# A change to a kernel

A Trainium2 kernel in raw Bass. Each change is traced through the code before it is run; then its result is given, and at the end why.

## The inputs

From the reference program:

~~~python
kernel_name = 'mk_conv_seq_d1_conv_nhwc768_1b4fcf'
_drawn_inputs = setup_inputs
def setup_inputs(seed: int = 0):
    np.random.seed(seed)
    _w = jnp.asarray
    def _rec_inputs():
        import jax
        import jax.numpy as jnp
        _gk = jax.random.key(seed)
        x = -4.65e-05 + 0.9999 * jax.random.normal(jax.random.fold_in(_gk, 1), (4, 128, 128, 768), jnp.float32)
        return x
    x = _rec_inputs()
    def _L0_conv_setup():
        import jax, jax.numpy as jnp
        import numpy as np
        HIDDEN = 768
        NUM_BLOCKS = 8
        BLOCK = HIDDEN // NUM_BLOCKS
        FACTOR = 1
        LAMBDA = 0.01
        SCALE = 0.02
        def _softshrink(v, lam):
            return jnp.sign(v) * jnp.maximum(jnp.abs(v) - lam, 0.0)
        key = jax.random.key(seed)
        k0, k1, k2, k3, k4 = jax.random.split(key, 5)
        B, H, W, C = (4, 128, 128, HIDDEN)
        x = jax.random.normal(k0, (B, H, W, C), dtype=jnp.float32)
        w1 = SCALE * jax.random.normal(k1, (2, NUM_BLOCKS, BLOCK, BLOCK * FACTOR), dtype=jnp.float32)
        b1 = SCALE * jax.random.normal(k2, (2, NUM_BLOCKS, BLOCK * FACTOR), dtype=jnp.float32)
        w2 = SCALE * jax.random.normal(k3, (2, NUM_BLOCKS, BLOCK * FACTOR, BLOCK), dtype=jnp.float32)
        b2 = SCALE * jax.random.normal(k4, (2, NUM_BLOCKS, BLOCK), dtype=jnp.float32)
        return {'x': x, 'w1': w1, 'b1': b1, 'w2': w2, 'b2': b2}
    _L0_conv_all = _L0_conv_setup()
    _L0_conv_in = {k: v for k, v in _L0_conv_all.items() if k in ('w1', 'b1', 'w2', 'b2', )}
    del _L0_conv_all
    return {
        "x": x,
        "L0_conv_w1": _L0_conv_in["w1"],
        "L0_conv_b1": _L0_conv_in["b1"],
        "L0_conv_w2": _L0_conv_in["w2"],
        "L0_conv_b2": _L0_conv_in["b2"],
    }
def setup_inputs(seed=0):
    import zlib
    import numpy as np
    out = dict(_drawn_inputs(seed))
    spreads = {}
    factors = {'L0_conv_b1': 8.0}
    for name, (base, spread) in spreads.items():
        noise = np.random.default_rng([zlib.crc32(name.encode()), seed]).standard_normal(out[name].shape)
        drawn = base * np.exp(spread * noise) if base else spread * noise
        out[name] = jnp.asarray(drawn.astype(out[name].dtype))
    for name, factor in factors.items():
        out[name] = (out[name] * factor).astype(out[name].dtype)
    return out
~~~

## The kernel

This version passes the check below.

~~~python
from contextlib import ExitStack
import numpy as np
import concourse.bass as bass
from concourse import mybir
F32 = mybir.dt.float32
F32R = mybir.dt.float32r
ALU = mybir.AluOpType
ACT = mybir.ActivationFunctionType
IMAGES, SIZE, HIDDEN, BLOCKS = 4, 128, 768, 8
BLOCK = HIDDEN // BLOCKS
UNITS = IMAGES * BLOCKS
HALF = SIZE // 2
LAMBDA = 0.01
FW_EVEN, FW_ODD, FH, IH, FLIP_RE, FLIP_IM, IW_COS, IW_SIN = (slice(SIZE * i, SIZE * (i + 1)) for i in range(8))
STEPS = [(0, HALF)] + [(k, k + 1) for k in range(1, HALF - 1, 2)] + [(HALF - 1,)]
NS = len(STEPS)
FLIP_AT = 6
A_SLOTS = 4
NA = SIZE // A_SLOTS
CHUNK = 4
NQ = BLOCK // CHUNK
RING = 3
LAG = RING - 1
F_SLOTS = [(0, HALF + 1), (HALF + 1, SIZE)]
FQ = len(F_SLOTS)
NF = NQ * FQ
PIECES = [(1, 16), (17, 32), (33, 48), (49, HALF - 1)]
ROWS = [[(0, 17), (112, 128)], [(17, 33), (96, 112)], [(33, 49), (80, 96)], [(49, 80)]]
NP = len(PIECES)
FOLD_ROWS = 8
NFOLD = 2 * NP
NROWS = sum(map(len, ROWS))
A_ORDER = [g for i in range(NA // 2) for g in (i, NA - 1 - i)]
SEGMENTS = [(0, 0, BLOCK, 0, 0), (0, BLOCK, SIZE, 1, 0), (1, 0, HALF, 1, SIZE - BLOCK), (1, HALF, SIZE, 0, 0),
            (2, 0, BLOCK - HALF, 0, HALF), (2, BLOCK - HALF, SIZE, 1, 0)]
W2_COLUMNS = [0, 0, 2 * BLOCK, 4 * BLOCK, 6 * BLOCK, 6 * BLOCK]
NEGATED = [(BLOCK, SIZE, 0), (0, HALF, 2 * BLOCK), (BLOCK - HALF, HALF, 6 * BLOCK), (HALF, SIZE, 6 * BLOCK)]
def constants():
    k = np.arange(SIZE)
    cos = np.cos(2 * np.pi * np.outer(k, k) / SIZE)
    sin = np.sin(2 * np.pi * np.outer(k, k) / SIZE)
    kw = np.arange(1, HALF)
    even = np.zeros((SIZE, SIZE))
    even[:, 0], even[:, 1] = cos[:, 0], cos[:, HALF]
    even[:, 2::2], even[:, 3::2] = cos[:, kw], -sin[:, kw]
    odd = np.zeros((SIZE, SIZE))
    odd[:, 0:-2:2], odd[:, 1:-2:2] = sin[:, kw], cos[:, kw]
    odd[:, -2], odd[:, -1] = cos[:, 0], cos[:, HALF]
    fh = np.concatenate([cos[:HALF + 1], sin[HALF + 1:]])
    fh[[0, HALF]] /= 2
    ih = np.concatenate([cos[:, :HALF + 1], -sin[:, HALF + 1:]], axis=1)
    iw_cos, iw_sin = np.zeros((SIZE, SIZE)), np.zeros((SIZE, SIZE))
    iw_cos[0], iw_cos[1] = cos[0], cos[HALF]
    iw_sin[0], iw_sin[1] = -cos[0], -cos[HALF]
    iw_cos[2::2], iw_cos[3::2] = 2 * cos[kw], -2 * sin[kw]
    iw_sin[2::2], iw_sin[3::2] = -2 * sin[kw], -2 * cos[kw]
    flip = np.eye(SIZE)[(-k) % SIZE]
    scale = 1.0 / SIZE
    parts = [even * scale, odd * scale, fh, ih, (np.eye(SIZE) + flip) / 2, (np.eye(SIZE) - flip) / 2,
             iw_cos * scale, iw_sin * scale]
    return np.concatenate(parts, axis=1).astype(np.float32)
def fourier_mlp(nc, x, w1, b1, w2, b2, dft, out):
    with ExitStack() as ctx:
        def sb(name, shape, dtype=F32):
            return ctx.enter_context(nc.sbuf_tensor(name, shape, dtype))
        def sem(name):
            return ctx.enter_context(nc.semaphore(name))
        xs = [sb(f"x{i}", [SIZE, SIZE, BLOCK]) for i in range(2)]
        spectrum = sb("spectrum", [SIZE, (SIZE + 2) * SIZE])
        U = spectrum[:, :].rearrange("p (j s) -> p j s", s=SIZE)
        mixed = [sb(f"mixed{i}", [SIZE, 2, 2 * BLOCK]) for i in range(2)]
        hidden = [sb(f"hidden{i}", [SIZE, 3, SIZE]) for i in range(2)]
        biased = [sb(f"biased{i}", [SIZE, 4, BLOCK]) for i in range(2)]
        clipped = [sb(f"clipped{i}", [SIZE, 4, BLOCK]) for i in range(2)]
        real_kw = sb("real_kw", [SIZE, 4, BLOCK])
        sums_high, sums_low = (sb(f"sums_{x}", [SIZE, RING, SIZE, CHUNK], F32R) for x in ("high", "low"))
        doubled = sb("doubled", [SIZE, FOLD_ROWS, BLOCK])
        mats = sb("mats", [SIZE, 6 * SIZE])
        iw_high, iw_low = (sb(f"iw_{x}", [SIZE, 2, SIZE], F32R) for x in ("high", "low"))
        w1t = [sb(f"w1t{i}", [BLOCK, 3 * BLOCK]) for i in range(2)]
        w2t = [sb(f"w2t{i}", [SIZE, 8 * BLOCK]) for i in range(2)]
        b1t = [sb(f"b1t{i}", [SIZE, 3]) for i in range(2)]
        b2t = [sb(f"b2t{i}", [SIZE, 4, BLOCK]) for i in range(2)]
        psum = ctx.enter_context(nc.psum_tensor("psum", [SIZE, 8, 512], F32))
        def bank(i, p=SIZE, n=512):
            return psum[0:p, i, 0:n]
        def bank_a(g):
            return bank(4 + g % 4, BLOCK)
        def bank_b(s):
            return bank(s % 2, SIZE, 4 * BLOCK).rearrange("p (k y) -> p k y", k=2)
        def bank_c(s):
            return bank(2 + s % 2, SIZE, 3 * SIZE).rearrange("p (t y) -> p t y", t=3)
        def bank_d(s):
            return bank(4 + s % 2, SIZE, 4 * BLOCK)
        bank_flip = bank(6, SIZE, 2 * BLOCK).rearrange("p (k c) -> p k c", k=2)
        def bank_e(q):
            return bank(4 + q % 4).rearrange("p (c h) -> p h c", h=SIZE)
        def bank_f(q, j):
            lo, hi = F_SLOTS[j]
            return bank(FQ * (q % 2) + j, SIZE, (hi - lo) * CHUNK).rearrange("p (h c) -> p h c", c=CHUNK)
        x_loaded = [[sem(f"x_loaded{i}_{p}") for p in range(NP)] for i in range(2)]
        x_folded = [sem(f"x_folded{i}") for i in range(2)]
        x_stored = [sem(f"x_stored{i}") for i in range(2)]
        w_loaded = [sem(f"w_loaded{i}") for i in range(2)]
        W_LOADS = 1 + 3 * len(SEGMENTS) + 2
        mats_loaded, iw_loaded = sem("mats_loaded"), sem("iw_loaded")
        iw_split = sem("iw_split")
        padding_set = sem("padding_set")
        w_negated = sem("w_negated")
        u_zeroed = sem("u_zeroed")
        a_done, a_copied = sem("a_done"), sem("a_copied")
        b_done, b_copied = sem("b_done"), sem("b_copied")
        c_done, relu_done = sem("c_done"), sem("relu_done")
        d_done, bias_added, clip_done, shrunk = sem("d_done"), sem("bias_added"), sem("clip_done"), sem("shrunk")
        flip_done, flip_copied = sem("flip_done"), sem("flip_copied")
        e_done, high_copied, low_copied = sem("e_done"), sem("high_copied"), sem("low_copied")
        f_done, f_added = sem("f_done"), sem("f_added")
        pool_steps, dve_sums = sem("pool_steps"), sem("dve_sums")
        unfold_even, unfolded = sem("unfold_even"), sem("unfolded")
        block = ctx.enter_context(nc.Block())
        PAIRS = UNITS // 2
        PER_IMAGE = BLOCKS // 2
        def channels(m, par):
            return bass.ds((m % PER_IMAGE) * (2 * BLOCK) + par * BLOCK, BLOCK)
        def pixels(t, m, par):
            return t[m // PER_IMAGE].rearrange("h w c -> w h c")[:, :, channels(m, par)]
        def mirrored(t, lo, hi):
            return t[:, SIZE - hi:SIZE - lo + 1, :][:, ::-1, :]
        def tiles(s):
            return 3 if len(STEPS[s]) == 2 else 2
        @block.sync
        def _(sp):
            def load_x(m, par):
                src = pixels(x, m, par)
                for p, rows in enumerate(ROWS):
                    for lo, hi in rows:
                        sp.dma_start(xs[par][:, lo:hi, :], src[:, lo:hi, :]).then_inc(x_loaded[par][p], 16)
            def load_w(m, par):
                blk = (m % PER_IMAGE) * 2 + par
                def put(dst, src):
                    sp.dma_start(dst, src).then_inc(w_loaded[par], 16)
                put(w1t[par][:, BLOCK:].rearrange("p (r o) -> p r o", r=2), w1[:, blk].rearrange("r i o -> i r o"))
                for (tile, lo, hi, r, c), col in zip(SEGMENTS, W2_COLUMNS):
                    rows = slice(c, c + hi - lo)
                    for half in range(2):
                        put(w2t[par][lo:hi, col + half * BLOCK:col + (half + 1) * BLOCK], w2[half ^ r, blk, rows])
                    with nc.allow_non_contiguous_dma(reason="a bias on each partition"):
                        put(b1t[par][lo:hi, tile:tile + 1], b1[r, blk, rows].unsqueeze(1))
                for k in range(2):
                    put(b2t[par][:, 2 * k:2 * k + 2], b2[:, blk].partition_broadcast(SIZE))
            def store(m, par):
                dst = pixels(out, m, par)
                for i, rows in enumerate(ROWS):
                    sp.wait_ge(unfolded, (m * 2 + par) * NP + (i + 1))
                    for lo, hi in rows:
                        sp.dma_start(dst[:, lo:hi, :], xs[par][:, lo:hi, :]).then_inc(x_stored[par], 16)
            sp.dma_start(mats[:, :], dft[:, 0:6 * SIZE]).then_inc(mats_loaded, 16)
            sp.dma_start(biased[0][:, :, :].rearrange("p a b -> p (a b)")[:, 0:2 * SIZE],
                         dft[:, 6 * SIZE:]).then_inc(iw_loaded, 16)
            load_x(0, 0)
            load_w(0, 0)
            load_x(0, 1)
            load_w(0, 1)
            with sp.Fori(0, PAIRS - 1) as m:
                for par in range(2):
                    store(m, par)
                    sp.wait_ge(x_stored[par], (m + 1) * (16 * NROWS))
                    load_x(m + 1, par)
                    load_w(m + 1, par)
            for par in range(2):
                store(PAIRS - 1, par)
            for par in range(2):
                sp.wait_ge(x_stored[par], PAIRS * 16 * NROWS)
        @block.gpsimd
        def _(pool):
            def fold(m, par):
                t = xs[par]
                steps = (m * 2 + par - 1) * (2 * NFOLD)
                for i in range(NFOLD):
                    lo, hi = i * FOLD_ROWS + 1, min((i + 1) * FOLD_ROWS, HALF - 1)
                    if i % 2 == 0:
                        pool.wait_ge(x_loaded[par][i // 2], (m + 1) * (16 * len(ROWS[i // 2])))
                    up, down, twice = t[:, lo:hi + 1, :], mirrored(t, lo, hi), doubled[:, 0:hi + 1 - lo]
                    if i > 0:
                        pool.wait_ge(x_folded[par], m * NFOLD + i)
                    pool.tensor_tensor(twice, down, down, ALU.add).then_inc(pool_steps, 1)
                    pool.tensor_tensor(up, up, down, ALU.add).then_inc(pool_steps, 1)
                    ends = t[:, 0:1] if i == 0 else t[:, HALF:HALF + 1]
                    if i in (0, NFOLD - 1):
                        pool.tensor_tensor(ends, ends, ends, ALU.add)
                    pool.wait_ge(pool_steps, steps + 2 * (i + 1))
                    pool.tensor_tensor(down, up, twice, ALU.subtract).then_inc(x_folded[par], 1)
            fold(0, 1)
            with pool.Fori(1, PAIRS) as m:
                for par in range(2):
                    pool.wait_ge(x_folded[1 - par], (m + par) * NFOLD)
                    fold(m, par)
        @block.scalar
        def _(act):
            with act.Fori(0, PAIRS) as m:
                for par in range(2):
                    n = m * 2 + par
                    for i, g in enumerate(A_ORDER):
                        act.wait_ge(a_done, n * NA + (i + 1))
                        src = bank_a(i).rearrange("p (s j) -> p j s", s=A_SLOTS)
                        lo = g * A_SLOTS
                        if lo < HALF:
                            last = act.activation(U[0:BLOCK, 0:SIZE, lo:lo + A_SLOTS], src, ACT.Copy)
                        elif lo == HALF:
                            act.activation(U[0:BLOCK, 0:SIZE, lo:lo + 1], src[:, :, 0:1], ACT.Copy)
                            last = act.activation(U[0:BLOCK, 2:SIZE + 2, lo + 1:lo + A_SLOTS], src[:, :, 1:], ACT.Copy)
                        else:
                            last = act.activation(U[0:BLOCK, 2:SIZE + 2, lo:lo + A_SLOTS], src, ACT.Copy)
                        last.then_inc(a_copied, 1)
                    act.wait_ge(w_loaded[par], (m + 1) * W_LOADS * 16)
                    for s in range(NS + 1):
                        if s < NS:
                            k = len(STEPS[s])
                            act.wait_ge(b_done, n * NS + (s + 1))
                            act.activation(mixed[s % 2][:, 0:k], bank_b(s)[:, 0:k], ACT.Copy).then_inc(b_copied, 1)
                        if s > 0:
                            t = s - 1
                            act.wait_ge(c_done, n * NS + (t + 1))
                            for tile in range(tiles(t)):
                                last = act.activation(hidden[t % 2][:, tile], bank_c(t)[:, tile], ACT.Relu,
                                                      bias=b1t[par][:, tile:tile + 1])
                            last.then_inc(relu_done, 1)
                        if s == FLIP_AT + 1:
                            act.wait_ge(flip_done, n + 1)
                            act.activation(U[:, 0:2, 0:BLOCK], bank_flip, ACT.Copy).then_inc(flip_copied, 1)
                    for q in range(NQ):
                        act.wait_ge(e_done, n * NQ + (q + 1))
                        act.activation(sums_high[:, q % RING], bank_e(q), ACT.Copy).then_inc(high_copied, 1)
        @block.vector
        def _(dve):
            for t in w2t:
                dve.memset(t[HALF:SIZE, 2 * BLOCK:4 * BLOCK], 0.0).then_inc(padding_set, 1)
                dve.memset(t[0:HALF, 4 * BLOCK:6 * BLOCK], 0.0).then_inc(padding_set, 1)
            iw = biased[0][:, :, :].rearrange("p a b -> p (a b)")[:, 0:2 * SIZE].rearrange("p (a b) -> p a b", a=2)
            dve.wait_ge(iw_loaded, 16)
            dve.tensor_copy(iw_high[:, :, :], iw).then_inc(iw_split, 1)
            dve.wait_ge(iw_split, 1)
            dve.tensor_tensor(iw_low[:, :, :], iw, iw_high[:, :, :], ALU.subtract).then_inc(iw_split, 1)
            t = xs[0]
            for i, (lo, hi) in enumerate(PIECES):
                up, down = t[:, lo:hi + 1, :], mirrored(t, lo, hi)
                dve.wait_ge(x_loaded[0][i], 16 * len(ROWS[i]))
                dve.tensor_tensor(up, up, down, ALU.add).then_inc(dve_sums, 1)
                ends = t[:, 0:1] if i == 0 else t[:, HALF:HALF + 1]
                if i in (0, NP - 1):
                    dve.tensor_tensor(ends, ends, ends, ALU.add)
                dve.wait_ge(dve_sums, i + 1)
                dve.scalar_tensor_tensor(down, down, -2.0, up, op0=ALU.mult, op1=ALU.add).then_inc(x_folded[0], 2)
            with dve.Fori(0, PAIRS) as m:
                for par in range(2):
                    n = m * 2 + par
                    t = xs[par]
                    dve.memset(U[0:BLOCK, SIZE:SIZE + 2, 0:HALF + 1], 0.0).then_inc(u_zeroed, 1)
                    dve.memset(U[0:BLOCK, 0:2, HALF + 1:SIZE], 0.0).then_inc(u_zeroed, 1)
                    dve.wait_ge(w_loaded[par], (m + 1) * W_LOADS * 16)
                    w1_im = slice(0, BLOCK)
                    dve.tensor_scalar(w1t[par][:, w1_im], w1t[par][:, 2 * BLOCK:], -1.0, None,
                                      ALU.mult).then_inc(w_negated, 1)
                    for lo, hi, col in NEGATED:
                        part = w2t[par][lo:hi, col:col + BLOCK]
                        dve.tensor_scalar(part, part, -1.0, None, ALU.mult).then_inc(w_negated, 1)
                    for s, kws in enumerate(STEPS):
                        rows = 2 * len(kws)
                        v, c = biased[s % 2][:, 0:rows], clipped[s % 2][:, 0:rows]
                        dve.wait_ge(d_done, n * NS + (s + 1))
                        dve.tensor_tensor(v, bank_d(s).rearrange("p (k c) -> p k c", c=BLOCK)[:, 0:rows],
                                          b2t[par][:, 0:rows], ALU.add).then_inc(bias_added, 1)
                        dve.wait_ge(bias_added, n * NS + (s + 1))
                        dve.tensor_scalar(c, v, LAMBDA, -LAMBDA, ALU.min, ALU.max).then_inc(clip_done, 1)
                        dve.wait_ge(clip_done, n * NS + (s + 1))
                        dst = real_kw[:, :, :] if s == 0 else U[:, 2 * kws[0]:2 * kws[0] + rows, 0:BLOCK]
                        dve.tensor_tensor(dst, v, c, ALU.subtract).then_inc(shrunk, 1)
                    for q in range(NQ + LAG):
                        if q < NQ:
                            dve.wait_ge(high_copied, n * NQ + (q + 1))
                            dve.tensor_tensor(sums_low[:, q % RING], bank_e(q), sums_high[:, q % RING],
                                              ALU.subtract).then_inc(low_copied, 1)
                        if q >= LAG:
                            c = (q - LAG) * CHUNK
                            for j, (lo, hi) in enumerate(F_SLOTS):
                                dve.wait_ge(f_done, n * NF + ((q - LAG) * FQ + (j + 1)))
                                part = t[:, lo:hi, c:c + CHUNK]
                                dve.scalar_tensor_tensor(part, part, 0.5, bank_f(q - LAG, j), op0=ALU.mult,
                                                         op1=ALU.add).then_inc(f_added, 1)
                    dve.wait_ge(f_added, n * NF + NF)
                    for lo, hi in PIECES:
                        dve.tensor_tensor(t[:, lo:hi + 1, :], t[:, lo:hi + 1, :], mirrored(t, lo, hi),
                                          ALU.add).then_inc(unfold_even, 1)
                    for i, (lo, hi) in enumerate(PIECES):
                        dve.wait_ge(unfold_even, n * NP + (i + 1))
                        dve.scalar_tensor_tensor(mirrored(t, lo, hi), mirrored(t, lo, hi), -2.0, t[:, lo:hi + 1, :],
                                                 op0=ALU.mult, op1=ALU.add).then_inc(unfolded, 1)
        @block.tensor
        def _(pe):
            def mat(columns):
                return mats[:, columns]
            def stage_a(m, par, n):
                for at, g in enumerate(A_ORDER):
                    if at % (NA // NP) == 0:
                        pe.wait_ge(x_folded[par], m * NFOLD + 2 * (at // (NA // NP) + 1))
                    if at >= 4:
                        pe.wait_ge(a_copied, n * NA + (at - 3))
                    for i in range(A_SLOTS):
                        slot = g * A_SLOTS + i
                        last = pe.matmul(bank_a(at)[:, i * SIZE:(i + 1) * SIZE], xs[par][:, slot, :],
                                         mat(FW_EVEN if slot <= HALF else FW_ODD), start=True, stop=True)
                    last.then_inc(a_done, 1)
            def stage_b(par, n, s):
                if s == 0:
                    pe.wait_ge(w_negated, (n + 1) * (1 + len(NEGATED)))
                    pe.wait_ge(u_zeroed, n * 2 + 2)
                    pe.wait_ge(a_copied, n * NA + NA)
                    pe.wait_ge(f_added, n * NF)
                if s >= 2:
                    pe.wait_ge(b_copied, n * NS + (s - 1))
                for k, kw in enumerate(STEPS[s]):
                    re, im = (kw // HALF, SIZE + kw // HALF) if kw % HALF == 0 else (2 * kw, 2 * kw + 1)
                    pe.matmul(bank_b(s)[:, k], U[0:BLOCK, re], w1t[par][:, BLOCK:], start=True, stop=False)
                    last = pe.matmul(bank_b(s)[:, k], U[0:BLOCK, im], w1t[par][:, :2 * BLOCK], start=False, stop=True)
                last.then_inc(b_done, 1)
            def stage_c(n, s):
                pe.wait_ge(b_copied, n * NS + (s + 1))
                if s >= 2:
                    pe.wait_ge(relu_done, n * NS + (s - 1))
                flat = mixed[s % 2][:, :, :].rearrange("p k y -> p (k y)")
                for tile in range(tiles(s)):
                    last = pe.matmul(bank_c(s)[:, tile], flat[:, tile * SIZE:(tile + 1) * SIZE], mat(FH),
                                     start=True, stop=True)
                last.then_inc(c_done, 1)
            def stage_d(par, n, s):
                pe.wait_ge(relu_done, n * NS + (s + 1))
                if s >= 2:
                    pe.wait_ge(bias_added, n * NS + (s - 1))
                one, both = 2 * BLOCK, len(STEPS[s]) * 2 * BLOCK
                h, w, sums_d = hidden[s % 2], w2t[par], bank_d(s)
                pe.matmul(sums_d[:, 0:both], h[:, 1], w[:, one:one + both], start=True, stop=False)
                last = pe.matmul(sums_d[:, 0:one], h[:, 0], w[:, 0:one], start=False, stop=both == one)
                if both > one:
                    last = pe.matmul(sums_d[:, one:both], h[:, 2], w[:, 3 * one:], start=False, stop=True)
                last.then_inc(d_done, 1)
            def flip(n):
                pe.wait_ge(shrunk, n * NS + 1)
                pe.matmul(bank_flip, mat(FLIP_RE), real_kw[:, 0::2], start=True, stop=False)
                pe.matmul(bank_flip, mat(FLIP_IM), real_kw[:, 1::2], start=False, stop=True).then_inc(flip_done, 1)
            def stage_e(n, q):
                if q == 0:
                    pe.wait_ge(shrunk, n * NS + NS)
                    pe.wait_ge(flip_copied, n + 1)
                if q >= 4:
                    pe.wait_ge(low_copied, n * NQ + (q - 3))
                for i in range(CHUNK):
                    last = pe.matmul(bank_e(q)[:, :, i], U[:, 0:SIZE, q * CHUNK + i], mat(IH), start=True, stop=True)
                last.then_inc(e_done, 1)
            def stage_f(n, q):
                pe.wait_ge(low_copied, n * NQ + (q + 1))
                for j, (lo, hi) in enumerate(F_SLOTS):
                    if q >= 2:
                        pe.wait_ge(f_added, n * NF + ((q - 2) * FQ + (j + 1)))
                    high, low = sums_high[:, q % RING, lo:hi], sums_low[:, q % RING, lo:hi]
                    pe.matmul(bank_f(q, j), iw_high[:, j], high, start=True, stop=False)
                    pe.matmul(bank_f(q, j), iw_high[:, j], low, start=False, stop=False)
                    pe.matmul(bank_f(q, j), iw_low[:, j], high, start=False, stop=True).then_inc(f_done, 1)
            pe.wait_ge(iw_split, 2)
            pe.wait_ge(mats_loaded, 16)
            pe.wait_ge(padding_set, 2 * len(w2t))
            with pe.Fori(0, PAIRS) as m:
                for par in range(2):
                    n = m * 2 + par
                    stage_a(m, par, n)
                    for s in range(NS + 2):
                        if s < NS:
                            stage_b(par, n, s)
                        if 1 <= s <= NS:
                            stage_c(n, s - 1)
                        if s >= 2:
                            stage_d(par, n, s - 2)
                        if s == FLIP_AT:
                            flip(n)
                    for q in range(NQ + LAG):
                        if q < NQ:
                            stage_e(n, q)
                        if q >= LAG:
                            stage_f(n, q - LAG)
INPUTS = ["x", "L0_conv_w1", "L0_conv_b1", "L0_conv_w2", "L0_conv_b2"]
def kernel(**inputs):
    import concourse.bacc as bacc
    from concourse.bass_utils import run_bass_kernel_spmd
    nc = bacc.Bacc("TRN2", target_bir_lowering=False, num_devices=1)
    arrays = {name: np.ascontiguousarray(inputs[name]) for name in INPUTS}
    arrays["dft"] = constants()
    args = [nc.dram_tensor(name, a.shape, F32, kind="ExternalInput").ap() for name, a in arrays.items()]
    out = nc.dram_tensor("out", arrays["x"].shape, F32, kind="ExternalOutput").ap()
    fourier_mlp(nc, *args, out)
    result = run_bass_kernel_spmd(nc, [arrays], core_ids=[0])
    return result.results[0]["out"]
~~~

## The check

Each version is built for the chip and then run in the instruction-level simulator with its race detector on. The run must end, and the outputs must be finite and agree with the reference within bounds. A version can fail by a data race, a semaphore race, a deadlock, NaN or inf, wrong values, a read of memory that it has not written, or a refusal by the build. The simulator fills memory that was never written with NaN and refuses most reads of bytes that still belong to an earlier tile.

## Change 1, to the kernel above

~~~diff
--- before.py
+++ after.py
@@ -14,7 +14,6 @@
 FW_EVEN, FW_ODD, FH, IH, FLIP_RE, FLIP_IM, IW_COS, IW_SIN = (slice(SIZE * i, SIZE * (i + 1)) for i in range(8))
 STEPS = [(0, HALF)] + [(k, k + 1) for k in range(1, HALF - 1, 2)] + [(HALF - 1,)]
 NS = len(STEPS)
-FLIP_AT = 6
 A_SLOTS = 4
 NA = SIZE // A_SLOTS
 CHUNK = 4
@@ -33,8 +32,8 @@
 A_ORDER = [g for i in range(NA // 2) for g in (i, NA - 1 - i)]
 SEGMENTS = [(0, 0, BLOCK, 0, 0), (0, BLOCK, SIZE, 1, 0), (1, 0, HALF, 1, SIZE - BLOCK), (1, HALF, SIZE, 0, 0),
             (2, 0, BLOCK - HALF, 0, HALF), (2, BLOCK - HALF, SIZE, 1, 0)]
-W2_COLUMNS = [0, 0, 2 * BLOCK, 4 * BLOCK, 6 * BLOCK, 6 * BLOCK]
-NEGATED = [(BLOCK, SIZE, 0), (0, HALF, 2 * BLOCK), (BLOCK - HALF, HALF, 6 * BLOCK), (HALF, SIZE, 6 * BLOCK)]
+W2_COLUMNS = [tile * 2 * BLOCK for tile, *_ in SEGMENTS]
+NEGATED = [(BLOCK, SIZE, 0), (0, HALF, 2 * BLOCK), (BLOCK - HALF, HALF, 4 * BLOCK), (HALF, SIZE, 4 * BLOCK)]
 def constants():
     k = np.arange(SIZE)
     cos = np.cos(2 * np.pi * np.outer(k, k) / SIZE)
@@ -69,7 +68,9 @@
         spectrum = sb("spectrum", [SIZE, (SIZE + 2) * SIZE])
         U = spectrum[:, :].rearrange("p (j s) -> p j s", s=SIZE)
         mixed = [sb(f"mixed{i}", [SIZE, 2, 2 * BLOCK]) for i in range(2)]
-        hidden = [sb(f"hidden{i}", [SIZE, 3, SIZE]) for i in range(2)]
+        hidden = [sb(f"hidden{i}", [SIZE, 2, SIZE]) for i in range(2)]
+        hidden_high, hidden_low = ([sb(f"hidden_{x}{i}", [SIZE, SIZE], F32R) for i in range(2)] for x in ("high", "low"))
+        relu1 = [sb(f"relu1_{i}", [SIZE, SIZE]) for i in range(2)]
         biased = [sb(f"biased{i}", [SIZE, 4, BLOCK]) for i in range(2)]
         clipped = [sb(f"clipped{i}", [SIZE, 4, BLOCK]) for i in range(2)]
         real_kw = sb("real_kw", [SIZE, 4, BLOCK])
@@ -78,14 +79,16 @@
         mats = sb("mats", [SIZE, 6 * SIZE])
         iw_high, iw_low = (sb(f"iw_{x}", [SIZE, 2, SIZE], F32R) for x in ("high", "low"))
         w1t = [sb(f"w1t{i}", [BLOCK, 3 * BLOCK]) for i in range(2)]
-        w2t = [sb(f"w2t{i}", [SIZE, 8 * BLOCK]) for i in range(2)]
+        w2t = [sb(f"w2t{i}", [SIZE, 6 * BLOCK]) for i in range(2)]
+        w2_high, w2_low = (sb(f"w2_{x}", [SIZE, 4 * BLOCK], F32R) for x in ("high", "low"))
         b1t = [sb(f"b1t{i}", [SIZE, 3]) for i in range(2)]
-        b2t = [sb(f"b2t{i}", [SIZE, 4, BLOCK]) for i in range(2)]
+        b2t = [sb(f"b2t{i}", [SIZE, 2, BLOCK]) for i in range(2)]
         psum = ctx.enter_context(nc.psum_tensor("psum", [SIZE, 8, 512], F32))
         def bank(i, p=SIZE, n=512):
             return psum[0:p, i, 0:n]
-        def bank_a(g):
-            return bank(4 + g % 4, BLOCK)
+        AHEAD = 2
+        def bank_a(par, at):
+            return bank(2 + at if par == 1 and at < AHEAD else 4 + at % 4, BLOCK)
         def bank_b(s):
             return bank(s % 2, SIZE, 4 * BLOCK).rearrange("p (k y) -> p k y", k=2)
         def bank_c(s):
@@ -95,18 +98,20 @@
         bank_flip = bank(6, SIZE, 2 * BLOCK).rearrange("p (k c) -> p k c", k=2)
         def bank_e(q):
             return bank(4 + q % 4).rearrange("p (c h) -> p h c", h=SIZE)
-        def bank_f(q, j):
+        F_TURNS = [1, 2]
+        def bank_f(par, q, j):
             lo, hi = F_SLOTS[j]
-            return bank(FQ * (q % 2) + j, SIZE, (hi - lo) * CHUNK).rearrange("p (h c) -> p h c", c=CHUNK)
+            return bank(FQ * (q % F_TURNS[par]) + j, SIZE, (hi - lo) * CHUNK).rearrange("p (h c) -> p h c", c=CHUNK)
         x_loaded = [[sem(f"x_loaded{i}_{p}") for p in range(NP)] for i in range(2)]
         x_folded = [sem(f"x_folded{i}") for i in range(2)]
         x_stored = [sem(f"x_stored{i}") for i in range(2)]
         w_loaded = [sem(f"w_loaded{i}") for i in range(2)]
-        W_LOADS = 1 + 3 * len(SEGMENTS) + 2
+        W_LOADS = 1 + 3 * len(SEGMENTS) + 1
         mats_loaded, iw_loaded = sem("mats_loaded"), sem("iw_loaded")
         iw_split = sem("iw_split")
         padding_set = sem("padding_set")
-        w_negated = sem("w_negated")
+        w_negated, w2_split = sem("w_negated"), sem("w2_split")
+        relu1_done, low_done = sem("relu1_done"), sem("low_done")
         u_zeroed = sem("u_zeroed")
         a_done, a_copied = sem("a_done"), sem("a_copied")
         b_done, b_copied = sem("b_done"), sem("b_copied")
@@ -146,8 +151,7 @@
                         put(w2t[par][lo:hi, col + half * BLOCK:col + (half + 1) * BLOCK], w2[half ^ r, blk, rows])
                     with nc.allow_non_contiguous_dma(reason="a bias on each partition"):
                         put(b1t[par][lo:hi, tile:tile + 1], b1[r, blk, rows].unsqueeze(1))
-                for k in range(2):
-                    put(b2t[par][:, 2 * k:2 * k + 2], b2[:, blk].partition_broadcast(SIZE))
+                put(b2t[par][:, :, :], b2[:, blk].partition_broadcast(SIZE))
             def store(m, par):
                 dst = pixels(out, m, par)
                 for i, rows in enumerate(ROWS):
@@ -202,7 +206,7 @@
                     n = m * 2 + par
                     for i, g in enumerate(A_ORDER):
                         act.wait_ge(a_done, n * NA + (i + 1))
-                        src = bank_a(i).rearrange("p (s j) -> p j s", s=A_SLOTS)
+                        src = bank_a(par, i).rearrange("p (s j) -> p j s", s=A_SLOTS)
                         lo = g * A_SLOTS
                         if lo < HALF:
                             last = act.activation(U[0:BLOCK, 0:SIZE, lo:lo + A_SLOTS], src, ACT.Copy)
@@ -221,21 +225,21 @@
                         if s > 0:
                             t = s - 1
                             act.wait_ge(c_done, n * NS + (t + 1))
+                            parts = [hidden[t % 2][:, 0], hidden_high[t % 2][:, :], hidden[t % 2][:, 1]]
                             for tile in range(tiles(t)):
-                                last = act.activation(hidden[t % 2][:, tile], bank_c(t)[:, tile], ACT.Relu,
+                                last = act.activation(parts[tile], bank_c(t)[:, tile], ACT.Relu,
                                                       bias=b1t[par][:, tile:tile + 1])
                             last.then_inc(relu_done, 1)
-                        if s == FLIP_AT + 1:
-                            act.wait_ge(flip_done, n + 1)
-                            act.activation(U[:, 0:2, 0:BLOCK], bank_flip, ACT.Copy).then_inc(flip_copied, 1)
+                    act.wait_ge(flip_done, n + 1)
+                    act.activation(U[:, 0:2, 0:BLOCK], bank_flip, ACT.Copy).then_inc(flip_copied, 1)
                     for q in range(NQ):
                         act.wait_ge(e_done, n * NQ + (q + 1))
                         act.activation(sums_high[:, q % RING], bank_e(q), ACT.Copy).then_inc(high_copied, 1)
         @block.vector
         def _(dve):
-            for t in w2t:
-                dve.memset(t[HALF:SIZE, 2 * BLOCK:4 * BLOCK], 0.0).then_inc(padding_set, 1)
-                dve.memset(t[0:HALF, 4 * BLOCK:6 * BLOCK], 0.0).then_inc(padding_set, 1)
+            for t in (w2_high, w2_low):
+                dve.memset(t[HALF:SIZE, 0:2 * BLOCK].bitcast(F32), 0.0).then_inc(padding_set, 1)
+                dve.memset(t[0:HALF, 2 * BLOCK:].bitcast(F32), 0.0).then_inc(padding_set, 1)
             iw = biased[0][:, :, :].rearrange("p a b -> p (a b)")[:, 0:2 * SIZE].rearrange("p (a b) -> p a b", a=2)
             dve.wait_ge(iw_loaded, 16)
             dve.tensor_copy(iw_high[:, :, :], iw).then_inc(iw_split, 1)
@@ -254,7 +258,7 @@
             with dve.Fori(0, PAIRS) as m:
                 for par in range(2):
                     n = m * 2 + par
-                    t = xs[par]
+                    x_unit = xs[par]
                     dve.memset(U[0:BLOCK, SIZE:SIZE + 2, 0:HALF + 1], 0.0).then_inc(u_zeroed, 1)
                     dve.memset(U[0:BLOCK, 0:2, HALF + 1:SIZE], 0.0).then_inc(u_zeroed, 1)
                     dve.wait_ge(w_loaded[par], (m + 1) * W_LOADS * 16)
@@ -264,17 +268,39 @@
                     for lo, hi, col in NEGATED:
                         part = w2t[par][lo:hi, col:col + BLOCK]
                         dve.tensor_scalar(part, part, -1.0, None, ALU.mult).then_inc(w_negated, 1)
-                    for s, kws in enumerate(STEPS):
-                        rows = 2 * len(kws)
-                        v, c = biased[s % 2][:, 0:rows], clipped[s % 2][:, 0:rows]
-                        dve.wait_ge(d_done, n * NS + (s + 1))
-                        dve.tensor_tensor(v, bank_d(s).rearrange("p (k c) -> p k c", c=BLOCK)[:, 0:rows],
-                                          b2t[par][:, 0:rows], ALU.add).then_inc(bias_added, 1)
-                        dve.wait_ge(bias_added, n * NS + (s + 1))
-                        dve.tensor_scalar(c, v, LAMBDA, -LAMBDA, ALU.min, ALU.max).then_inc(clip_done, 1)
-                        dve.wait_ge(clip_done, n * NS + (s + 1))
-                        dst = real_kw[:, :, :] if s == 0 else U[:, 2 * kws[0]:2 * kws[0] + rows, 0:BLOCK]
-                        dve.tensor_tensor(dst, v, c, ALU.subtract).then_inc(shrunk, 1)
+                    dve.wait_ge(w_negated, (n + 1) * (1 + len(NEGATED)))
+                    halves = [(slice(0, HALF), slice(0, 2 * BLOCK)), (slice(HALF, SIZE), slice(2 * BLOCK, 4 * BLOCK))]
+                    for rows, cols in halves:
+                        dve.tensor_copy(w2_high[rows, cols], w2t[par][rows, 2 * BLOCK:4 * BLOCK]).then_inc(w2_split, 1)
+                    dve.wait_ge(w2_split, n * 4 + 2)
+                    for rows, cols in halves:
+                        dve.tensor_tensor(w2_low[rows, cols], w2t[par][rows, 2 * BLOCK:4 * BLOCK], w2_high[rows, cols],
+                                          ALU.subtract).then_inc(w2_split, 1)
+                    for s in range(NS + 1):
+                        if s < NS:
+                            dve.wait_ge(c_done, n * NS + (s + 1))
+                            dve.tensor_scalar(relu1[s % 2][:, :], bank_c(s)[:, 1], b1t[par][:, 1:2], 0.0,
+                                              ALU.add, ALU.max).then_inc(relu1_done, 1)
+                            dve.wait_ge(relu1_done, n * NS + (s + 1))
+                            dve.wait_ge(relu_done, n * NS + (s + 1))
+                            dve.tensor_tensor(hidden_low[s % 2][:, :], relu1[s % 2][:, :], hidden_high[s % 2][:, :],
+                                              ALU.subtract).then_inc(low_done, 1)
+                        if s > 0:
+                            t, kws = s - 1, STEPS[s - 1]
+                            rows = 2 * len(kws)
+                            v, c = biased[t % 2][:, 0:rows], clipped[t % 2][:, 0:rows]
+                            pairs = "p (k r) c -> p k r c"
+                            dve.wait_ge(d_done, n * NS + (t + 1))
+                            dve.tensor_tensor(
+                                v.rearrange(pairs, r=2),
+                                bank_d(t).rearrange("p (k r c) -> p k r c", r=2, c=BLOCK)[:, 0:len(kws)],
+                                b2t[par][:, :, :].unsqueeze(1).broadcast_to([SIZE, len(kws), 2, BLOCK]),
+                                ALU.add).then_inc(bias_added, 1)
+                            dve.wait_ge(bias_added, n * NS + (t + 1))
+                            dve.tensor_scalar(c, v, LAMBDA, -LAMBDA, ALU.min, ALU.max).then_inc(clip_done, 1)
+                            dve.wait_ge(clip_done, n * NS + (t + 1))
+                            dst = real_kw[:, :, :] if t == 0 else U[:, 2 * kws[0]:2 * kws[0] + rows, 0:BLOCK]
+                            dve.tensor_tensor(dst, v, c, ALU.subtract).then_inc(shrunk, 1)
                     for q in range(NQ + LAG):
                         if q < NQ:
                             dve.wait_ge(high_copied, n * NQ + (q + 1))
@@ -284,30 +310,30 @@
                             c = (q - LAG) * CHUNK
                             for j, (lo, hi) in enumerate(F_SLOTS):
                                 dve.wait_ge(f_done, n * NF + ((q - LAG) * FQ + (j + 1)))
-                                part = t[:, lo:hi, c:c + CHUNK]
-                                dve.scalar_tensor_tensor(part, part, 0.5, bank_f(q - LAG, j), op0=ALU.mult,
+                                part = x_unit[:, lo:hi, c:c + CHUNK]
+                                dve.scalar_tensor_tensor(part, part, 0.5, bank_f(par, q - LAG, j), op0=ALU.mult,
                                                          op1=ALU.add).then_inc(f_added, 1)
                     dve.wait_ge(f_added, n * NF + NF)
                     for lo, hi in PIECES:
-                        dve.tensor_tensor(t[:, lo:hi + 1, :], t[:, lo:hi + 1, :], mirrored(t, lo, hi),
+                        dve.tensor_tensor(x_unit[:, lo:hi + 1, :], x_unit[:, lo:hi + 1, :], mirrored(x_unit, lo, hi),
                                           ALU.add).then_inc(unfold_even, 1)
                     for i, (lo, hi) in enumerate(PIECES):
                         dve.wait_ge(unfold_even, n * NP + (i + 1))
-                        dve.scalar_tensor_tensor(mirrored(t, lo, hi), mirrored(t, lo, hi), -2.0, t[:, lo:hi + 1, :],
+                        dve.scalar_tensor_tensor(mirrored(x_unit, lo, hi), mirrored(x_unit, lo, hi), -2.0, x_unit[:, lo:hi + 1, :],
                                                  op0=ALU.mult, op1=ALU.add).then_inc(unfolded, 1)
         @block.tensor
         def _(pe):
             def mat(columns):
                 return mats[:, columns]
-            def stage_a(m, par, n):
-                for at, g in enumerate(A_ORDER):
+            def stage_a(m, par, n, first, end):
+                for at, g in list(enumerate(A_ORDER))[first:end]:
                     if at % (NA // NP) == 0:
                         pe.wait_ge(x_folded[par], m * NFOLD + 2 * (at // (NA // NP) + 1))
                     if at >= 4:
                         pe.wait_ge(a_copied, n * NA + (at - 3))
                     for i in range(A_SLOTS):
                         slot = g * A_SLOTS + i
-                        last = pe.matmul(bank_a(at)[:, i * SIZE:(i + 1) * SIZE], xs[par][:, slot, :],
+                        last = pe.matmul(bank_a(par, at)[:, i * SIZE:(i + 1) * SIZE], xs[par][:, slot, :],
                                          mat(FW_EVEN if slot <= HALF else FW_ODD), start=True, stop=True)
                     last.then_inc(a_done, 1)
             def stage_b(par, n, s):
@@ -327,21 +353,27 @@
                 pe.wait_ge(b_copied, n * NS + (s + 1))
                 if s >= 2:
                     pe.wait_ge(relu_done, n * NS + (s - 1))
+                    pe.wait_ge(relu1_done, n * NS + (s - 1))
                 flat = mixed[s % 2][:, :, :].rearrange("p k y -> p (k y)")
                 for tile in range(tiles(s)):
                     last = pe.matmul(bank_c(s)[:, tile], flat[:, tile * SIZE:(tile + 1) * SIZE], mat(FH),
                                      start=True, stop=True)
                 last.then_inc(c_done, 1)
             def stage_d(par, n, s):
+                if s == 0:
+                    pe.wait_ge(w2_split, n * 4 + 4)
                 pe.wait_ge(relu_done, n * NS + (s + 1))
+                pe.wait_ge(low_done, n * NS + (s + 1))
                 if s >= 2:
                     pe.wait_ge(bias_added, n * NS + (s - 1))
                 one, both = 2 * BLOCK, len(STEPS[s]) * 2 * BLOCK
-                h, w, sums_d = hidden[s % 2], w2t[par], bank_d(s)
-                pe.matmul(sums_d[:, 0:both], h[:, 1], w[:, one:one + both], start=True, stop=False)
+                h, high, low, w, sums_d = hidden[s % 2], hidden_high[s % 2], hidden_low[s % 2], w2t[par], bank_d(s)
+                pe.matmul(sums_d[:, 0:both], high[:, :], w2_high[:, 0:both], start=True, stop=False)
+                pe.matmul(sums_d[:, 0:both], low[:, :], w2_high[:, 0:both], start=False, stop=False)
+                pe.matmul(sums_d[:, 0:both], high[:, :], w2_low[:, 0:both], start=False, stop=False)
                 last = pe.matmul(sums_d[:, 0:one], h[:, 0], w[:, 0:one], start=False, stop=both == one)
                 if both > one:
-                    last = pe.matmul(sums_d[:, one:both], h[:, 2], w[:, 3 * one:], start=False, stop=True)
+                    last = pe.matmul(sums_d[:, one:both], h[:, 1], w[:, 2 * one:], start=False, stop=True)
                 last.then_inc(d_done, 1)
             def flip(n):
                 pe.wait_ge(shrunk, n * NS + 1)
@@ -356,22 +388,22 @@
                 for i in range(CHUNK):
                     last = pe.matmul(bank_e(q)[:, :, i], U[:, 0:SIZE, q * CHUNK + i], mat(IH), start=True, stop=True)
                 last.then_inc(e_done, 1)
-            def stage_f(n, q):
+            def stage_f(par, n, q):
                 pe.wait_ge(low_copied, n * NQ + (q + 1))
                 for j, (lo, hi) in enumerate(F_SLOTS):
-                    if q >= 2:
-                        pe.wait_ge(f_added, n * NF + ((q - 2) * FQ + (j + 1)))
+                    if q >= F_TURNS[par]:
+                        pe.wait_ge(f_added, n * NF + ((q - F_TURNS[par]) * FQ + (j + 1)))
                     high, low = sums_high[:, q % RING, lo:hi], sums_low[:, q % RING, lo:hi]
-                    pe.matmul(bank_f(q, j), iw_high[:, j], high, start=True, stop=False)
-                    pe.matmul(bank_f(q, j), iw_high[:, j], low, start=False, stop=False)
-                    pe.matmul(bank_f(q, j), iw_low[:, j], high, start=False, stop=True).then_inc(f_done, 1)
+                    pe.matmul(bank_f(par, q, j), iw_high[:, j], high, start=True, stop=False)
+                    pe.matmul(bank_f(par, q, j), iw_high[:, j], low, start=False, stop=False)
+                    pe.matmul(bank_f(par, q, j), iw_low[:, j], high, start=False, stop=True).then_inc(f_done, 1)
             pe.wait_ge(iw_split, 2)
             pe.wait_ge(mats_loaded, 16)
-            pe.wait_ge(padding_set, 2 * len(w2t))
+            pe.wait_ge(padding_set, 4)
             with pe.Fori(0, PAIRS) as m:
                 for par in range(2):
                     n = m * 2 + par
-                    stage_a(m, par, n)
+                    stage_a(m, par, n, AHEAD * par, NA)
                     for s in range(NS + 2):
                         if s < NS:
                             stage_b(par, n, s)
@@ -379,13 +411,14 @@
                             stage_c(n, s - 1)
                         if s >= 2:
                             stage_d(par, n, s - 2)
-                        if s == FLIP_AT:
-                            flip(n)
+                    flip(n)
+                    if par == 0:
+                        stage_a(m, 1, n + 1, 0, AHEAD)
                     for q in range(NQ + LAG):
                         if q < NQ:
                             stage_e(n, q)
                         if q >= LAG:
-                            stage_f(n, q - LAG)
+                            stage_f(par, n, q - LAG)
 INPUTS = ["x", "L0_conv_w1", "L0_conv_b1", "L0_conv_w2", "L0_conv_b2"]
 def kernel(**inputs):
     import concourse.bacc as bacc
~~~

### Trace

1. Hunks in order.
- `FLIP_AT` is removed. `W2_COLUMNS` becomes [0,0,192,192,384,384], and the tile 2 entries of `NEGATED` move to column 384.
- `hidden` drops to 2 tiles. `hidden_high`, `hidden_low` and `relu1` are new.
- `w2t` narrows to 576 columns, `w2_high` and `w2_low` are new, and `b2t` is halved.
- `bank_a(par, at)` puts the first two groups of par 1 in banks 2 and 3. `bank_f` uses one turn for par 0.
- `W_LOADS` becomes 20. Semaphores `w2_split`, `relu1_done` and `low_done` are new.
- ACT writes `hidden_high` through `parts`, and its flip copy moves after the step loop.
- DVE zeroes the padding of `w2_high`/`w2_low`, splits w2, and gains a relu and a subtract per step. The bias add broadcasts `b2t`.
- PE: `stage_a` takes a range, `stage_c` and `stage_d` take new waits, `stage_d` has three products on tile 1, flip moves, and two groups of the next unit run early.

2. Space in bytes per partition. xs 98304, spectrum 66560, mixed 3072, hidden 2048, high/low 2048, relu1 1024, biased 3072, clipped 3072, real_kw 1536, sums 12288, doubled 3072, mats 3072, iw 2048, w1t 2304, w2t 4608, w2 split 3072, b1t 24, b2t 1536. The sum is 212760. The Trainium skill's SBUF page gives about 208 KiB usable. It fits by about 70 bytes; padding each `b1t` to 32 bytes leaves about 30.

3. Does the w2 layout still match? Tile 1 sits in columns 192:384: rows 0:64 with r=1 (first half negated by `(0, HALF, 192)`), rows 64:128 with r=0. The copies put rows 0:64 in `w2_high` columns 0:192 and rows 64:128 in 192:384. The zeroed parts are rows 64:128 of 0:192 and rows 0:64 of 192:384. Every byte is written, and the block form equals the former padding. Tile 2 reads `w[:, 2 * one:]`, which is 384:576. For s=32, `both` is 192, and the stale half of the mixed tile meets zero rows with finite data.

4. Split ordering. DVE waits `w_negated` at (n+1)*5, copies, waits `w2_split` n*4+2, then subtracts. PE waits n*4+4 at s=0. For unit n+1, DVE rewrites the single `w2_high` only after waiting `d_done` through 33 of unit n, so PE's reads have ended. `W_LOADS` = 1+18+1 = 20 agrees with the puts.

5. Step loop, deadlock question. PE at s does B(s), C(s-1), D(s-2). D(k) needs `low_done` for k, which DVE reaches after the bias of D(k-2), already issued. C(k+1) needs relu and relu1 of k-1; that DVE iteration comes after the bias of D(k-3), also issued. At s=33 DVE waits D(32) with no further C. The waits make progress.

6. Reuse of the new pairs. ACT writes `hidden_high[t%2]` after C(t). PE issues C(t) at s=t+1, after D(t-2) at s=t, and D(t-2) had waited `low_done`. Matmuls complete in order, so the readers of t-2 are done. `hidden_low` and `relu1` close by the same chain through `c_done`. `low` reads `hidden_high` after `relu_done`, and `relu1` after `relu1_done`.

7. Early stage A. After flip(n) of par 0, groups 0 and 1 go to banks 2 and 3, last read as `bank_c` for s=32 and 31. D(32) waited both `relu_done` and `low_done`, so those reads ended. Par 0's F uses only banks 0 and 1. Could ACT overwrite U before E(n) reads it? ACT waits `e_done` n*24+24 before the next unit's loop, so no. `x_folded[1]` of m depends on the store of unit (m-1,1), which precedes this point. At at=4, bank 4 was last a `bank_e`, drained by `low_copied`; at=6 on bank 6 waits group 2's copy (n*32+3).

8. F turns and flip. Par 0, F(q) waits `f_added` for (q-1, j). DVE reaches that in its iteration q+1, needing E(q+1) and F(q-1), both issued before F(q). Par 1's banks 2 and 3 are free after D(32). The next B(0) waits `f_added` n*48. Flip uses bank 6, and E(0) waits `flip_copied`; ACT writes U rows 0:2, while DVE writes rows from 2 up.

9. Operands. The bias add has one PSUM input and a step-0 broadcast source. The relu on DVE takes PSUM plus a `[P,1]` pointer from `b1t`, loaded before. The new two-input SBUF subtracts start both inputs in one quadrant. Whether the builder objects to zeros written through `.bitcast(F32)` into F32R tiles, the Trainium skill does not say; zero needs no rounding.

10. New readers of `bank_c`. ACT: `act.wait_ge(c_done, n * NS + (t + 1))`, then activations over `bank_c(t)[:, tile]`. DVE: `dve.wait_ge(c_done, n * NS + (s + 1))`, then `tensor_scalar(relu1..., bank_c(s)[:, 1], ...)`. For n=0, s=0 both wait for 1 and both read bank 2, partitions 0 to 127. DVE's wait on `relu_done` comes only after its relu, before the subtract. ACT never waits on `relu1_done`; only PE does, in `stage_c`.

11. Is there another order? ACT at loop s=1 first waits `b_done` 2 and copies bank 1, then reads bank 2. DVE reads bank 2 as soon as it gets to the wait. No semaphore runs between the two reads. A middle trip, s=16, has the same pair on bank 2, and s=32 also. Both are reads of settled data, so no value is ill-defined by plain memory order. However, the Trainium skill's PSUM page says that ScalarE and VectorE reads of one bank and quadrant at the same time raise `PSUM_COLLISION`, reads against reads included, with wrong data returned. Tile 1 is the same bytes for both; tiles 0 and 2 share the bank.

12. Comparison with the other shared bank: `bank_e` is read by ACT and DVE too, but DVE waits `high_copied` there, so those reads are ordered. `bank_c` has no such line.

13. Weighing. Layout, counts, reuse, early groups and space all close. The one open place is the unordered ACT and DVE reads of `bank_c` in every step. That is a bank conflict by the page's rule, possible on any schedule in which they overlap, first at step 0. What remains uncertain is whether the detector counts two reads. The forecast is a bank conflict, with a pass as the main alternative.

Verdict before the run: it fails with a data race (chance of passing: 42 in 100).

### Result

The version failed with a data race.

~~~text
PsumBankConflict: PSUM bank conflict (core 0): Activation READ(psum) and the earlier DVE READ(psum) both use PSUM bank 2, partitions 0-31, and nothing orders them: the earlier instruction is DVE instruction #28 and engine Activation is only synchronized with DVE instructions through #23.
Prior Instruction I-1754 : DVE TensorScalarPtr wait:S[c_done]>=R[DVE_tmp_1751] out=[dt.float32@relu1_0_set:[[128, 128], [1, 128]]] in=[dt.float32@psum_set+1152:[[4096, 128], [1, 128]], dt.float32@b1t0_set+1:[[3, 128], [1, 1]], 0] op0=AluOpType.add reverse0=False op1=AluOpType.max reverse1=False apply_transpose=False is_tensor_scalar_addr=False is_scalar_tensor_tensor=False is_tensor_tensor_scan=False negate_second_output=False  update:S[relu1_done]++1
Current Instruction I-829 : ACT Activation wait:S[c_done]>=R[Activation_tmp_820] out=[dt.float32@hidden0_set:[[256, 128], [1, 128]]] in=[dt.float32@psum_set+1024:[[4096, 128], [1, 128]], dt.float32@b1t0_set:[[3, 128], [1, 1]], 1, 0] func=ActivationFunctionType.Relu 
~~~

## Trying a fix

Steps 10 to 12 found this fault: DVE's relu (I-1754, tile 1, `psum_set+1152`) and ACT's relu (I-829, tile 0, `psum_set+1024`) both read bank 2 behind `c_done` alone. A wait must order the engines; DVE already waits on `relu_done`, only too late.

~~~diff
--- before.py
+++ after.py
@@ -280,8 +280,8 @@
                         if s < NS:
                             dve.wait_ge(c_done, n * NS + (s + 1))
+                            dve.wait_ge(relu_done, n * NS + (s + 1))
                             dve.tensor_scalar(relu1[s % 2][:, :], bank_c(s)[:, 1], b1t[par][:, 1:2], 0.0,
                                               ALU.add, ALU.max).then_inc(relu1_done, 1)
                             dve.wait_ge(relu1_done, n * NS + (s + 1))
-                            dve.wait_ge(relu_done, n * NS + (s + 1))
                             dve.tensor_tensor(hidden_low[s % 2][:, :], relu1[s % 2][:, :], hidden_high[s % 2][:, :],
                                               ALU.subtract).then_inc(low_done, 1)
~~~

ACT raises `relu_done` on its last read of `bank_c(s)`, so DVE now reads afterwards. Its next read of that bank follows C(s+2), which waits for `relu1_done`; across units D(32) waits for `low_done`. ACT's relu of s needs no DVE work of step s, so no cycle arises. No count or space changes. A second fault hidden by the first, in the early groups or the F32R split, is the remaining risk. Chance of passing: 87 in 100.

The patched version passed the check.

The run confirms that ordering the two reads clears the check; the patched version was not run on a chip. The patch cures the fault: DVE's relu of a step now follows ACT's last relu of that step, so what is given up is their overlap on one bank, which was the fault, and DVE's freedom to do its relu first, for instance during ACT's copy of `bank_b`. Every part of the change stays. DVE's `c_done` wait is now implied by `relu_done`. The code shows no other place to mend.

## Why change 1 failed

The deciding rule is in the Trainium skill's PSUM page: two engines on one bank and quadrant at the same time collide, reads against reads included. Before the change only ACT read `bank_c`, and PE's `relu_done` wait kept the next write to that bank behind those reads.

On a chip (not run), overlapping reads would raise `PSUM_COLLISION`, status 1004, and mostly return wrong data, by that page.

The trace in hindsight. The forecast was right, and by the real cause. Steps 10 and 11 decided it, and step 12 gave the right contrast with `bank_e`, where `high_copied` orders the readers.

One slip in step 10: it says that only PE waits on `relu1_done`, but DVE waits on it too, before its subtract; nothing turned on it. Recounted and agreeing: 212760 bytes, NS of 33, `W_LOADS` of 20, `f_added` at n*48, and the early groups' banks 2 and 3.

The result settles step 13's doubt: the detector does count two reads. The patched version's pass settles step 9's open point about `.bitcast(F32)` and step 2's margin, both for the builder and simulator only. The trace named no second fault, and none showed once the first was mended.

To carry over. When a change adds a second engine reading a PSUM bank, check that a semaphore orders the two reads themselves: waiting on the same producer semaphore orders neither, and on trn2 two engines' reads of one bank and quadrant collide when they overlap in time.
